# A change to a kernel

A Trainium2 kernel in raw Bass. Each change is traced through the code before it is run; then its result is given, and at the end why.

## The inputs

From the reference program:

~~~python
kernel_name = 'mk_adj_ffn_d1_adj_r2_3ca6a2'
_drawn_inputs = setup_inputs
def setup_inputs(seed: int=0):
    np.random.seed(seed)
    _w = jnp.asarray
    def _rec_inputs():
        import jax
        import jax.numpy as jnp
        _gk = jax.random.key(seed)
        x = -0.0002928 + 1 * jax.random.normal(jax.random.fold_in(_gk, 1), (128, 128, 128), jnp.float32)
        _a = jax.random.bernoulli(jax.random.fold_in(_gk, 2), 0.125, (128, 128))
        adj = _a.astype(jnp.int32)
        return (x, adj)
    x, adj = _rec_inputs()
    def _L0_gnn_setup():
        import jax, jax.numpy as jnp
        import numpy as np
        LEAKY_ALPHA = 0.2
        key = jax.random.key(seed)
        k1, k2, k3, k4 = jax.random.split(key, 4)
        B, N, Fin, Fout = (8, 1024, 128, 128)
        h = jax.random.normal(k1, (B, N, Fin), dtype=jnp.float32)
        adj = jax.random.randint(k2, (N, N), 0, 2, dtype=jnp.int32)
        W = jax.random.normal(k3, (Fin, Fout), dtype=jnp.float32) * (1.414 * (6.0 / (Fin + Fout)) ** 0.5)
        a = jax.random.normal(k4, (2 * Fout, 1), dtype=jnp.float32) * (1.414 * (6.0 / (2 * Fout + 1)) ** 0.5)
        return {'h': h, 'adj': adj, 'W': W, 'a': a}
    _L0_gnn_all = _L0_gnn_setup()
    _L0_gnn_in = {k: v for k, v in _L0_gnn_all.items() if k in ('W', 'a')}
    del _L0_gnn_all
    def _L0_ffn_setup():
        import jax, jax.numpy as jnp
        import numpy as np
        TOP_K = 2
        LN_EPS = 1e-05
        key = jax.random.key(seed)
        ks = jax.random.split(key, 8)
        B, S, D, E, H = (16, 512, 128, 8, 512)
        x = jax.random.normal(ks[0], (B, S, D), dtype=jnp.float32)
        Wr = jax.random.normal(ks[1], (D, E), dtype=jnp.float32) * 0.1
        br = jnp.zeros((E,), dtype=jnp.float32)
        ln_g = jnp.ones((E, D), dtype=jnp.float32)
        ln_b = jnp.zeros((E, D), dtype=jnp.float32)
        W1 = jax.random.normal(ks[2], (E, D, H), dtype=jnp.float32) * (1.0 / np.sqrt(D))
        b1 = jnp.zeros((E, H), dtype=jnp.float32)
        W2 = jax.random.normal(ks[3], (E, H, D), dtype=jnp.float32) * (1.0 / np.sqrt(H))
        b2 = jnp.zeros((E, D), dtype=jnp.float32)
        return {'x': x, 'Wr': Wr, 'br': br, 'ln_g': ln_g, 'ln_b': ln_b, 'W1': W1, 'b1': b1, 'W2': W2, 'b2': b2}
    _L0_ffn_all = _L0_ffn_setup()
    _L0_ffn_in = {k: v for k, v in _L0_ffn_all.items() if k in ('Wr', 'br', 'ln_g', 'ln_b', 'W1', 'b1', 'W2', 'b2')}
    del _L0_ffn_all
    return {'x': x, 'adj': adj, 'L0_gnn_W': _L0_gnn_in['W'], 'L0_gnn_a': _L0_gnn_in['a'], 'L0_ffn_Wr': _L0_ffn_in['Wr'], 'L0_ffn_br': _L0_ffn_in['br'], 'L0_ffn_ln_g': _L0_ffn_in['ln_g'], 'L0_ffn_ln_b': _L0_ffn_in['ln_b'], 'L0_ffn_W1': _L0_ffn_in['W1'], 'L0_ffn_b1': _L0_ffn_in['b1'], 'L0_ffn_W2': _L0_ffn_in['W2'], 'L0_ffn_b2': _L0_ffn_in['b2']}
def setup_inputs(seed=0):
    import zlib
    import numpy as np
    out = dict(_drawn_inputs(seed))
    spreads = {'L0_ffn_br': (0.0, 0.1),
     'L0_ffn_ln_g': (1.0, 0.2),
     'L0_ffn_ln_b': (0.0, 0.286),
     'L0_ffn_b1': (0.0, 0.288),
     'L0_ffn_b2': (0.0, 0.1)}
    factors = {}
    for name, (base, spread) in spreads.items():
        noise = np.random.default_rng([zlib.crc32(name.encode()), seed]).standard_normal(out[name].shape)
        drawn = base * np.exp(spread * noise) if base else spread * noise
        out[name] = jnp.asarray(drawn.astype(out[name].dtype))
    for name, factor in factors.items():
        out[name] = (out[name] * factor).astype(out[name].dtype)
    return out
~~~

## The kernel

This version passes the check below. Parts that the changes do not touch are left out, as marked.

~~~python
import concourse.bass as bass
from concourse import mybir
from contextlib import ExitStack
F32 = mybir.dt.float32
F16 = mybir.dt.float16
BF16 = mybir.dt.bfloat16
I32 = mybir.dt.int32
ALU = mybir.AluOpType
ACT = mybir.ActivationFunctionType
AXX = mybir.AxisListType.X
B, N, D = 128, 128, 128
E, H = 8, 512
HC = H // 128
GB = 4
NG = B // GB
CB = 8
BLK = 4 * GB
PAIRS = 2 * B * N
TP = 512
TC = TP // 128
NT = PAIRS // TP + E
RB, YB = 4, 2
CAP = B * N + TP
META = 4
ROW = D + META
EPS = 1e-5
ROUTE = 20
SLOPE = 0.2
GUESS = float(0x5f3759df)
NEG = -1e30
WS = 64.0
def program(nc, x, adj, W, a, Wr, br, ln_g, ln_b, W1, b1, W2, b2, out):
    ctx = ExitStack()
    with ctx:
        def sb(name, shape, dt=F32):
            return ctx.enter_context(nc.sbuf_tensor(name, shape, dt))
        def sem(name):
            return ctx.enter_context(nc.semaphore(name))
        rows_d = nc.dram_tensor("rows_d", [E * CAP + TP, ROW], I32).ap()
        y_d = nc.dram_tensor("y_d", [PAIRS, D], F32).ap()
        ps = ctx.enter_context(nc.psum_tensor("ps", [128, 8, 512], F32))
        def bank(n):
            return ps[:, n, :].rearrange("p (b d) -> p b d", b=GB)
# ... lines 44 to 46 left out
        ident = sb("ident", [128, 128])
        ident16 = sb("ident16", [128, 128], F16)
        ones_b = sb("ones_b", [128, 128], BF16)
        tri_b = sb("tri_b", [128, 128], BF16)
        ones2 = sb("ones2", [2, 128], F16)
        rev = sb("rev", [128, E])
        ecap = sb("ecap", [128, E])
        ids = sb("ids", [128, B], I32)
        pad = sb("pad", [128, ROW], I32)
        tile_no = sb("tile_no", [128, NT])
        iota_i = sb("iota_i", [128, 2 * E + NT], I32)
        zero8 = sb("zero8", [128, E])
        adj_i = sb("adj_i", [128, 128], I32)
        mask_bias = sb("mask_bias", [128, 128])
        mask_b = sb("mask_b", [128, 128], BF16)
# ... lines 62 to 74 left out
        w_stage = sb("w_stage", [128, 2, H])
        w1h = sb("w1h", [128, E * H], F16)
        w1l = sb("w1l", [128, E * H], F16)
        w2h = sb("w2h", [128, E * H], F16)
        w2l = sb("w2l", [128, E * H], F16)
        b1c = sb("b1c", [128, E * HC])
        b2_f = sb("b2_f", [1, E * D])
        b2_h = sb("b2_h", [1, E * D], F16)
        b2_l = sb("b2_l", [1, E * D], F16)
        b2_hl = sb("b2_hl", [2, E * D], F16)
        arena = sb("arena", [128, 10 * 2 * GB * 128])
        h, hT, wh, e_sc, p, pT, hp, ex, xn, xnT = (
            arena[:, n * 2 * GB * 128:(n + 1) * 2 * GB * 128].rearrange("p (a b d) -> p a b d", a=2, b=GB)
            for n in range(10))
# ... lines 89 to 97 left out
        veps = sb("veps", [128, 2, 3 * GB])
        half_bits = sb("half_bits", [128, 3 * GB], I32)
        guess = sb("guess", [128, 3 * GB])
        root = sb("root", [128, 3 * GB])
# ... lines 102 to 107 left out
        lg = sb("lg", [128, BLK, E])
        lg2 = sb("lg2", [128, BLK, E])
        eq = sb("eq", [128, BLK, E])
        top1 = sb("top1", [128, BLK])
        top2 = sb("top2", [128, BLK])
        pick = sb("pick", [128, 2, BLK])
        oh1 = sb("oh1", [128, BLK, E])
        oh2 = sb("oh2", [128, BLK, E])
        both = sb("both", [128, BLK, E], BF16)
        blk_sum = sb("blk_sum", [128, E])
        seen = sb("seen", [128, E])
        seen_b = sb("seen_b", [128, E], BF16)
        gap = sb("gap", [128, BLK])
        egap = sb("egap", [128, BLK])
        den = sb("den", [128, BLK])
        rk = sb("rk", [128, BLK, E])
        pos = sb("pos", [128, 2, BLK])
        meta = sb("meta", [128, BLK, META])
        row_out = sb("row_out", [128, 4, GB, ROW], I32)
        idx = sb("idx", [128, 2, 2 * GB], I32)
        til_i = sb("til_i", [128, E], I32)
        til = sb("til", [128, E])
        t0 = sb("t0", [128, E + 1])
        jump = sb("jump", [128, E])
        past = sb("past", [128, NT])
        rf = sb("rf", [128, NT])
        ef = sb("ef", [128, NT])
        code = sb("code", [128, NT])
        tabs = sb("tabs", [1, 2 * NT + E], I32)
        row_in = sb("row_in", [128, RB, TC, ROW], I32)
        rT = sb("rT", [128, 2, 2 * TP], F16)
        yw = sb("yw", [128, YB, TC, D])
        is_first = sb("is_first", [128, TC])
        w_sel = sb("w_sel", [128, RB, TC])
        y_idx = sb("y_idx", [128, RB, TC], I32)
        s_const = sem("s_const")
        s_w_rows = sem("s_w_rows")
# ... lines 145 to 191 left out
        s_vq = sem("s_vq")
        s_scales = sem("s_scales")
        s_xn = sem("s_xn")
        s_xn_hi = sem("s_xn_hi")
        s_xn_lo = sem("s_xn_lo")
        s_xT_ps = sem("s_xT_ps")
        s_xT = sem("s_xT")
        s_l_ps = sem("s_l_ps")
        s_l = sem("s_l")
        s_route = sem("s_route")
        s_gap = sem("s_gap")
        s_egap = sem("s_egap")
        s_both = sem("s_both")
        s_seen = sem("s_seen")
        s_rank_ps = sem("s_rank_ps")
        s_rows = sem("s_rows")
        s_cnt_ps = sem("s_cnt_ps")
        s_tab_chain = sem("s_tab_chain")
        s_tab = sem("s_tab")
        s_pads = sem("s_pads")
        s_rT_ps = sem("s_rT_ps")
        s_rT = sem("s_rT")
        s_up_ps = sem("s_up_ps")
        s_gelu = sem("s_gelu")
        s_hid_hi = sem("s_hid_hi")
        s_hid_lo = sem("s_hid_lo")
        s_down_ps = sem("s_down_ps")
        s_yw = sem("s_yw")
        s_c_half = sem("s_c_half")
        s_c_sum = sem("s_c_sum")
        s_stored = sem("s_stored")
        s_scat = [sem(f"s_scat{n}") for n in range(2)]
        s_rows_in = [sem(f"s_rows_in{n}") for n in range(RB)]
        s_y_out = [sem(f"s_y_out{n}") for n in range(YB)]
        s_y_in = [sem(f"s_y_in{n}") for n in range(2)]
        def since(n, first):
            return not isinstance(n, int) or n >= first
        class Chain:
            def __init__(self, eng, sem, base, steps):
                self.eng, self.sem, self.base, self.steps, self.n = eng, sem, base, steps, 0
            def __call__(self, ins):
                self.step(ins)
                self.wait()
            def step(self, ins):
                self.n += 1
                ins.then_inc(self.sem, 1)
            def wait(self):
                self.eng.wait_ge(self.sem, self.base + self.n)
            def end(self):
                assert self.n == self.steps, self.n
        def group(g):
            return not isinstance(g, int) or 0 <= g < NG
        def of(g, b=None):
            return bass.ds(g * GB, GB) if b is None else bass.ds(g * GB + b, 1)
        def x1_of(g, b):
            return x1[:, of(g, b), :].rearrange("p a d -> p (a d)")
        LOOP_A = 8
        TURNS_A = (NG - 4 - LOOP_A) // 4
        def phase_a(eng, slot):
            for s in range(-4, LOOP_A):
                slot(s, s % 4, (s - 5) // 4)
            with eng.Fori(0, TURNS_A) as i:
                for k in range(4):
                    slot(i * 4 + (LOOP_A + k), (LOOP_A + k) % 4, i + (LOOP_A - 4) // 4)
            for s in range(LOOP_A + 4 * TURNS_A, NG + 5):
                slot(s, s % 4, (s - 5) // 4)
        def routes(s, k):
            return k == 1 and not (isinstance(s, int) and s < 5)
        FIRST_B = RB
        TURNS_B = (NT - FIRST_B - 2) // RB
        def phase_b(eng, slot):
            for s in range(-2, FIRST_B):
                slot(s, s % RB)
            with eng.Fori(0, TURNS_B) as i:
                for k in range(RB):
                    slot(i * RB + (FIRST_B + k), k)
            for s in range(FIRST_B + RB * TURNS_B, NT):
                slot(s, s % RB)
        def tile(t):
            return not isinstance(t, int) or 0 <= t < NT
        def ps_rT(q):
            return ps[:, q, :].bitcast(F16)
        ps_up = ps[:, 2:6, :]
        def ps_y(q):
            return ps[:, 6 + q, :].rearrange("p (s d) -> p s d", s=TC)
        def hid(q):
            return arena[:, q * HC * TP:(q + 1) * HC * TP].rearrange("p (c t) -> p c t", c=HC)
        def part_of(n):
            first = 2 * HC * TP + n * HC * TP // 2
            return arena[:, first:first + HC * TP // 2].bitcast(F16).rearrange("p (c t) -> p c t", c=HC)
        def hid_h(q):
            return part_of(2 * q)
        def hid_l(q):
            return part_of(2 * q + 1)
        def y_in(q):
            return (w1h, w1l)[q][:, :].bitcast(F32).rearrange("p (b d) -> p b d", b=CB)
        block = ctx.enter_context(nc.Block())
        @block.sync
        def _(sp):
            xv = x.rearrange("b n d -> n b d")
            def load_x(i):
                if since(i, 1):
                    sp.wait_ge(s_x_in, i * 16)
                v = bass.ds(i * CB, CB)
                sp.dma_start(x1[:, v, :], xv[:, v, :]).then_inc(s_x_in, 16)
            load_x(0)
            load_x(1)
            for dst, src in [(adj_i[:, :], adj), (w_gnn[:, :], W), (wr[:, :], Wr),
# ... lines 300 to 303 left out
                             (b2_f[:, :], b2.rearrange("(o e) d -> o (e d)", o=1))]:
                sp.dma_start(dst, src).then_inc(s_w_rows, 16)
            for n in range(2 * E):
                if n >= 1:
                    sp.wait_ge(s_w_staged, 16 * n)
                if n >= 2:
                    sp.wait_ge(s_w_lo, n - 1)
                if n >= 2 and n % 2 == 0:
                    sp.wait_ge(s_b1_mm, n // 2)
                if n % 2 == 0:
                    src, dst = W1[n // 2], w_stage[:, 0, :]
                else:
                    src = W2[n // 2].rearrange("(c p) d -> p c d", p=128)
                    dst = w_stage[:, 1, :].rearrange("p (c d) -> p c d", c=HC)
                sp.dma_start(dst, src).then_inc(s_w_staged, 16)
                if n in (5, 9):
                    load_x(2 if n == 5 else 3)
            sp.wait_ge(s_b2_parts, 2)
            sp.dma_start(b2_hl[0:1, :], b2_h[:, :]).then_inc(s_b2_moved, 16)
            sp.dma_start(b2_hl[1:2, :], b2_l[:, :]).then_inc(s_b2_moved, 16)
            with sp.Fori(4, B // CB) as i:
                load_x(i)
            sp.wait_ge(s_tab, 1)
            for q in range(2):
                sp.wait_ge(s_scat[q], 128 * (NG // 2))
            no_pair = pad[:, :].rearrange("p (c r) -> p c r", c=1).to_broadcast([128, TP // 128, ROW])
            for e in range(E):
                n_e = sp.value_load(tabs[0:1, 2 * NT + e:2 * NT + e + 1], min_val=0, max_val=B * N)
                sp.dma_start(rows_d[bass.ds(n_e + e * CAP, TP), :].rearrange("(c p) r -> p c r", p=128),
                             no_pair).then_inc(s_pads, 16)
            sp.dma_start(rows_d[E * CAP:E * CAP + TP, :].rearrange("(c p) r -> p c r", p=128),
                         no_pair).then_inc(s_pads, 16)
            sp.wait_ge(s_pads, 16 * (E + 1))
            def load_rows(t, k):
                r = sp.value_load(tabs[0:1, bass.ds(t, 1)], min_val=0, max_val=E * CAP)
                sp.dma_start(row_in[:, k, :, :], rows_d[bass.ds(r, TP), :].rearrange("(c p) r -> p c r", p=128))\
                    .then_inc(s_rows_in[k], 16)
            for k in range(RB):
                load_rows(k, k)
            with sp.Fori(1, NT // RB) as i:
                for k in range(RB):
                    sp.wait_ge(s_sel, i * (3 * RB) + 3 * (k - RB + 1))
                    load_rows(i * RB + k, k)
            for q in range(YB):
                sp.wait_ge(s_y_out[q], 16 * TC * NT // YB)
            yv = y_d.rearrange("(b n k) d -> n b (k d)", n=N, k=2)
            ov = out.rearrange("b n d -> n b d")
            def load_y(c, q):
                sp.dma_start(y_in(q), yv[:, bass.ds(c * CB, CB), :]).then_inc(s_y_in[q], 16)
            def store(c):
                sp.wait_ge(s_c_sum, c + 1)
                v = bass.ds(c * CB, CB)
                sp.dma_start(ov[:, v, :], x1[:, v, :]).then_inc(s_stored, 16)
            for q in range(2):
                load_y(q, q)
            with sp.Fori(0, B // CB // 2 - 1) as i:
                for q in range(2):
                    store(i * 2 + q)
                    load_y(i * 2 + (2 + q), q)
            for q in range(2):
                store(B // CB - 2 + q)
            sp.wait_ge(s_stored, 16 * (B // CB))
        @block.gpsimd
        def _(pool):
            for t, v in ((ident, 0.0), (tri_b, 1.0), (ones_b, 1.0), (ones2, 1.0), (ones_row, 1.0),
                         (seen, 0.0), (zero8, 0.0)):
                pool.memset(t[:, :], v).then_inc(s_const, 1)
            pool.memset(pad[:, 0:D], 0).then_inc(s_const, 1)
            pool.memset(pad[:, D:D + 1].bitcast(F32), PAIRS + 1.0).then_inc(s_const, 1)
            pool.memset(pad[:, D + 1:ROW], 0).then_inc(s_const, 1)
            pool.iota(ids[:, :], pattern=[[2 * N, B]], base=1, channel_multiplier=2).then_inc(s_const, 1)
            pool.iota(iota_i[:, 0:E], pattern=[[-1, E]], base=E, channel_multiplier=0).then_inc(s_const, 1)
            pool.iota(iota_i[:, E:2 * E], pattern=[[CAP, E]], base=0, channel_multiplier=0).then_inc(s_const, 1)
            pool.iota(iota_i[:, 2 * E:], pattern=[[1, NT]], base=0, channel_multiplier=0).then_inc(s_const, 1)
            pool.wait_ge(s_const, 14)
            pool.affine_select(out=ident[:, :], in_=ident[:, :], compare_op=ALU.not_equal, fill=1.0, base=0,
                               pattern=[[-1, 128]], channel_multiplier=1).then_inc(s_const, 1)
            pool.affine_select(out=tri_b[:, :], in_=tri_b[:, :], compare_op=ALU.is_gt, fill=0.0, base=0,
                               pattern=[[1, 128]], channel_multiplier=-1).then_inc(s_const, 1)
            def slot(s, k, j):
                g, q = s - 5, (k - 5) % 2
                if group(g):
                    pool.wait_ge(s_rows, g + 1)
                    pool.nop(nofuse=True)
                    for n in range(2 * GB):
                        pool.indirect_dma_start(
                            rows_d[:, :], bass.IndirectOffsetOnAxis(ap=idx[:, q, n:n + 1], axis=0),
                            row_out[:, (k + 3) % 4, n % GB, :], None).then_inc(s_scat[q], 16)
            phase_a(pool, slot)
            def slot_b(s, k):
                if tile(s) and not (isinstance(s, int) and s < 0):
                    pool.wait_ge(s_yw, s + 1)
                    pool.nop(nofuse=True)
                    for c in range(TC):
                        pool.indirect_dma_start(
                            y_d[:, :],
                            bass.IndirectOffsetOnAxis(ap=y_idx[:, k, c:c + 1], axis=0),
                            yw[:, k % YB, c, :], None, bounds_check=PAIRS - 1,
                            oob_is_err=False).then_inc(s_y_out[k % YB], 16)
            phase_b(pool, slot_b)
        @block.scalar
        def _(act):
            def slot(s, k, j):
                if isinstance(s, int) and 0 <= s + 3 < E:
                    e = s + 3
                    act.wait_ge(s_cols, 2)
# ... lines 410 to 415 left out
                if group(g):
                    act.wait_ge(s_wh_ps, g + 1)
                    if since(g, 2):
                        act.wait_ge(s_att_ps, g - 1)
                    act.copy(wh[:, q, :, :], ps_wh).then_inc(s_wh, 1)
# ... lines 421 to 432 left out
                if group(g):
                    act.wait_ge(s_s_ps, g + 1)
                    if since(g, 2):
                        act.wait_ge(s_leaky, g - 1)
                    act.activation(e_sc[:, q, :, :], ps_s, ACT.Relu, scale=SLOPE - 1.0).then_inc(s_relu, 1)
# ... lines 438 to 457 left out
                if group(g):
                    act.wait_ge(s_scales, g + 1)
                    if since(g, 2):
                        act.wait_ge(s_xT_ps, g - 1)
                        act.wait_ge(s_xn_lo, g - 1)
                    act.nop(nofuse=True)
                    for b in range(GB):
                        last = act.activation(xn[:, q, b, :], x1_of(g, b), ACT.Identity, bias=nbias2[:, q, b:b + 1],
                                              scale=rtot[:, q, b:b + 1])
                    last.then_inc(s_xn, 1)
                g, q = s + 3, (k + 3) % 2
                if group(g):
# ... lines 470 to 481 left out
            def slot_b(s, k):
                t, q = s + 2, k % 2
                if tile(t):
                    act.wait_ge(s_rT_ps, t + 1)
                    if since(t, 2):
                        act.wait_ge(s_up_ps, 2 * t - 2)
                    act.copy(rT[:, q, :], ps_rT(q)).then_inc(s_rT, 1)
                t, q = s + 1, (k + 1) % 2
                if tile(t):
                    e = act.value_load(tabs[0:1, bass.ds(t + NT, 1)], min_val=0, max_val=E - 1)
                    if since(t, 2):
                        act.wait_ge(s_hid_lo, 2 * t - 2)
                    for half in range(2):
                        act.wait_ge(s_up_ps, 2 * t + (half + 1))
                        act.nop(nofuse=True)
                        for c in range(half * HC // 2, (half + 1) * HC // 2):
                            last = act.activation(hid(q)[:, c, :], ps_up[:, c, :], ACT.Gelu,
                                                  bias=b1c[:, bass.ds(e * HC + c, 1)], scale=1.0 / WS)
                        last.then_inc(s_gelu, 1)
                t, q = s, k % 2
                if tile(t):
                    act.wait_ge(s_down_ps, t + 1)
                    act.wait_ge(s_sel, 3 * t + 3)
                    r = k % YB
                    if since(t, YB):
                        act.wait_ge(s_y_out[r], (t - r) * (16 * TC // YB))
                    for c in range(TC):
                        last = act.activation(yw[:, r, c, :], ps_y(q)[:, c, :], ACT.Copy,
                                              scale=w_sel[:, k, c:c + 1])
                    last.then_inc(s_yw, 1)
            phase_b(act, slot_b)
        @block.vector
        def _(dve):
            def spread(ap, shape, dim):
                return ap.unsqueeze(dim).to_broadcast(shape)
            dve.wait_ge(s_const, 16)
# ... lines 518 to 529 left out
            dve.memset(veps[:, :, :], 1.0).then_inc(s_veps_set, 1)
            dve.tensor_scalar(b2_h[:, :], b2_f[:, :], WS, None, ALU.mult).then_inc(s_b2_parts, 1)
            dve.wait_ge(s_b2_parts, 1)
            dve.scalar_tensor_tensor(b2_l[:, :], b2_f[:, :], WS, b2_h[:, :], ALU.mult, ALU.subtract).then_inc(s_b2_parts, 1)
            dve.wait_ge(s_cols_T, 1)
            dve.tensor_copy(cols[:, 0:50], ps[:, 0, 0:50]).then_inc(s_cols, 1)
            dve.wait_ge(s_cols, 1)
            dve.tensor_scalar(g_ws[:, :], cols[:, 32:40], WS, None, ALU.mult).then_inc(s_cols, 1)
            dve.wait_ge(s_wT_T, 1)
            dve.tensor_copy(w_gnnT[:, :], ps[:, 1, 0:128]).then_inc(s_wT, 1)
# ... lines 540 to 545 left out
            def stats(g, q, st, s_stats):
                dve.nop(nofuse=True)
                for b in range(GB):
                    last = dve.bn_stats(st[:, q, b, :], x1_of(g, b))
                last.then_inc(s_stats, 1)
            def mean_variance(g, q, st, mv, s_stats, s_aggr):
                dve.wait_ge(s_stats, g + 1)
                dve.nop(nofuse=True)
                for b in range(GB):
                    last = dve.bn_aggr(mv[:, q, b, :], st[:, q, b, :])
                last.then_inc(s_aggr, 1)
            ALLE = [128, BLK, E]
            def picks(j, c):
                dve.wait_ge(s_l, j * 4 + 4)
                c(dve.tensor_tensor(lg[:, :, :], lg[:, :, :], spread(br_rep[:, :], ALLE, 1), ALU.add))
                for src, top, oh, n in ((lg, top1, oh1, 0), (lg2, top2, oh2, 1)):
                    c(dve.tensor_reduce(top[:, :], src[:, :, :], AXX, ALU.max))
                    c(dve.tensor_tensor(eq[:, :, :], src[:, :, :], spread(top[:, :], ALLE, 2), ALU.is_equal))
                    c(dve.tensor_tensor(eq[:, :, :], eq[:, :, :], spread(rev[:, :], ALLE, 1), ALU.mult))
                    c(dve.tensor_reduce(pick[:, n, :], eq[:, :, :], AXX, ALU.max))
                    c(dve.tensor_tensor(oh[:, :, :], spread(pick[:, n, :], ALLE, 2), spread(rev[:, :], ALLE, 1),
                                        ALU.is_equal))
                    if n == 0:
                        c(dve.scalar_tensor_tensor(lg2[:, :, :], oh1[:, :, :], -3e38, lg[:, :, :], ALU.mult, ALU.add))
                        dve.tensor_copy(seen_b[:, :], seen[:, :]).then_inc(s_seen, 1)
                dve.tensor_tensor(both[:, :, :], oh1[:, :, :], oh2[:, :, :], ALU.add).then_inc(s_both, 1)
                dve.tensor_tensor(gap[:, :], top2[:, :], top1[:, :], ALU.subtract).then_inc(s_gap, 1)
            def places(j, c, k, ids_of):
                dve.wait_ge(s_both, j + 1)
                c(dve.tensor_reduce(blk_sum[:, :], both[:, :, :].rearrange("p b e -> p e b"), AXX, ALU.add))
                dve.tensor_tensor(seen[:, :], seen[:, :], blk_sum[:, :], ALU.add)
                dve.wait_ge(s_egap, j + 1)
                c(dve.tensor_scalar(den[:, :], egap[:, :], 1.0, None, ALU.add))
                c(dve.reciprocal(den[:, :], den[:, :]))
                c(dve.tensor_scalar(den[:, :], den[:, :], 1.0 / WS, None, ALU.mult))
                c(dve.tensor_tensor(meta[:, :, 3], den[:, :], egap[:, :], ALU.mult))
                dve.tensor_tensor(meta[:, :, 2], den[:, :], meta[:, :, 3], ALU.subtract)
                dve.tensor_copy(meta[:, :, 1], pick[:, 0, :])
                dve.tensor_copy(meta[:, :, 0], ids[:, ids_of])
                dve.wait_ge(s_rank_ps, j + 1)
                c(dve.tensor_tensor(rk[:, :, :], ps_r, spread(ecap[:, :], ALLE, 1), ALU.add))
                dve.tensor_tensor(eq[:, :, :], rk[:, :, :], oh1[:, :, :], ALU.mult)
                c(dve.tensor_tensor(lg2[:, :, :], rk[:, :, :], oh2[:, :, :], ALU.mult))
                dve.tensor_reduce(pos[:, 0, :], eq[:, :, :], AXX, ALU.add)
                c(dve.tensor_reduce(pos[:, 1, :], lg2[:, :, :], AXX, ALU.add))
            def rows(g, q, k):
                if since(g, 2):
                    dve.wait_ge(s_scat[q], (g - q) * 64)
                dve.wait_ge(s_xn_lo, g + 1)
                dve.tensor_copy(row_out[:, k, :, D:ROW].bitcast(F32), meta[:, k * GB:(k + 1) * GB, :])
                dve.tensor_copy(idx[:, q, :].rearrange("p (n b) -> p n b", n=2),
                                pos[:, :, k * GB:(k + 1) * GB]).then_inc(s_rows, 1)
            def slot(s, k, j):
                if isinstance(s, int) and 0 <= s + 3 < E:
                    e = s + 3
                    v = slice(e * H, (e + 1) * H)
                    dve.wait_ge(s_w_hi, 2 * e + 1)
                    dve.scalar_tensor_tensor(w1l[:, v], w_stage[:, 0, :], g_ws[:, e:e + 1], w1h[:, v],
                                             ALU.mult, ALU.subtract).then_inc(s_w_lo, 1)
                    dve.wait_ge(s_w_hi, 2 * e + 2)
                    dve.scalar_tensor_tensor(w2l[:, v], w_stage[:, 1, :], WS, w2h[:, v],
                                             ALU.mult, ALU.subtract).then_inc(s_w_lo, 1)
                    if e == E - 1:
                        dve.wait_ge(s_b1_mm, E)
                        dve.tensor_tensor(b1c[:, :], ps[:, 7, 0:E * HC], cols[:, 0:E * HC], ALU.add).then_inc(s_b1c, 1)
                q, q1 = k % 2, (k + 1) % 2
                roots = group(s + 3) or group(s - 1)
                v = veps[:, q1, :]
                if roots:
                    r = Chain(dve, s_root, (s + 3) * 9, 9)
                if group(s):
                    dve.wait_ge(s_p, s + 1)
                    dve.reciprocal(rsm[:, q, :], sm[:, q, :]).then_inc(s_rsm, 1)
                if roots:
                    if group(s + 3):
                        dve.wait_ge(s_veps1, s + 4)
                    if group(s - 1):
                        dve.wait_ge(s_vqe, s)
                    r.step(dve.tensor_scalar(half_bits[:, :], v.bitcast(I32), 1, None, ALU.logical_shift_right))
                if group(s + 1):
                    dve.wait_ge(s_relu, s + 2)
                    if since(s, 1):
                        dve.wait_ge(s_pT_ps, s)
                    dve.tensor_tensor(p[:, q1, :, :], ps_s, e_sc[:, q1, :, :], ALU.add).then_inc(s_leaky, 1)
                if roots:
                    r.wait()
                    r.step(dve.tensor_scalar(guess[:, :].bitcast(I32), half_bits[:, :], -1.0, GUESS, ALU.mult, ALU.add))
                if group(s):
                    dve.wait_ge(s_rsm, s + 1)
# ... lines 635 to 640 left out
                if group(s + 1):
                    dve.wait_ge(s_leaky, s + 2)
                    dve.tensor_reduce(nmx[:, q1, :], p[:, q1, :, :], AXX, ALU.max, negate=True).then_inc(s_nmx, 1)
                if roots:
                    r.wait()
                    r.step(dve.scalar_tensor_tensor(root[:, :], root[:, :], -0.1875, v, ALU.mult, ALU.mult))
                if group(s + 4):
                    dve.wait_ge(s_x_in, (s + 4 - q) * 8 + 16)
                    stats(s + 4, q, st1, s_stats1)
                if roots:
                    r.wait()
                    r.step(dve.scalar_tensor_tensor(root[:, :], root[:, :], 0.5625, guess[:, :], ALU.add, ALU.mult))
                if group(s - 2):
                    dve.wait_ge(s_l_ps, s - 1)
                    dve.tensor_tensor(lg[:, (k + 2) % 4 * GB:((k + 2) % 4 + 1) * GB, :], ps_l,
                                      spread(unsc[:, q, :], [128, GB, E], 2), ALU.mult).then_inc(s_l, 1)
                if roots:
                    r.wait()
                    r.step(dve.tensor_tensor(guess[:, :], root[:, :], root[:, :], ALU.mult))
                if group(s):
                    dve.wait_ge(s_ex, s + 1)
                    dve.scalar_tensor_tensor(x1[:, of(s), :], ex[:, q, :, :], 1.0, x1[:, of(s), :],
                                             ALU.min, ALU.add).then_inc(s_elu, 1)
                if roots:
                    r.wait()
                    r.step(dve.scalar_tensor_tensor(ratio[:, :], guess[:, :], 64 / 9, v, ALU.mult, ALU.mult))
                if group(s + 4):
                    mean_variance(s + 4, q, st1, mv1, s_stats1, s_aggr1)
                if roots:
                    r.wait()
                    r.step(dve.scalar_tensor_tensor(guess[:, :], ratio[:, :], -10 / 3, ratio[:, :], ALU.add, ALU.mult))
                if group(s):
                    dve.wait_ge(s_elu, s + 1)
                    dve.scalar_tensor_tensor(x1[:, of(s), :], hp[:, q, :, :], 0.0, x1[:, of(s), :],
                                             ALU.max, ALU.add).then_inc(s_x1, 1)
                if roots:
                    r.wait()
                    r.step(dve.scalar_tensor_tensor(rinv[:, q1, :], guess[:, :], 5.0, root[:, :], ALU.add, ALU.mult))
                if group(s + 4):
                    dve.wait_ge(s_aggr1, s + 5)
                    dve.tensor_scalar(veps[:, q, 0:GB], mv1[:, q, :, 1], EPS, None, ALU.add).then_inc(s_veps1, 1)
                if roots:
                    r.wait()
                    r.end()
                if group(s + 3):
                    dve.scalar_tensor_tensor(nbias1[:, q1, :], mv1[:, q1, :, 0], -1.0, rinv[:, q1, 0:GB],
                                             ALU.mult, ALU.mult).then_inc(s_nbias1, 1)
                if group(s - 1):
                    dve.tensor_tensor(rtot[:, q1, :], rinv[:, q1, GB:2 * GB], rinv[:, q1, 2 * GB:], ALU.mult).then_inc(s_rtot, 1)
                    dve.tensor_tensor(unsc[:, q1, :], veps[:, q1, 2 * GB:], rinv[:, q1, 2 * GB:], ALU.mult)
                if group(s):
                    dve.wait_ge(s_x1, s + 1)
                    stats(s, q, st2, s_stats2)
                if group(s - 1):
                    dve.wait_ge(s_rtot, s)
                    dve.scalar_tensor_tensor(nbias2[:, q1, :], mv2[:, q1, :, 0], -1.0, rtot[:, q1, :],
                                             ALU.mult, ALU.mult).then_inc(s_scales, 1)
                if routes(s, k):
                    c = Chain(dve, s_route, j * ROUTE, ROUTE)
                    picks(j, c)
                if group(s):
                    mean_variance(s, q, st2, mv2, s_stats2, s_aggr2)
                if group(s - 2):
                    g, kg = s - 2, (k + 2) % 4
                    dve.wait_ge(s_xn, g + 1)
                    if since(g, 4):
                        dve.wait_ge(s_scat[q], (g - q - 2) * 64)
                    hi, lo = (row_out[:, kg, :, n * D // 2:(n + 1) * D // 2].bitcast(F16) for n in range(2))
                    dve.tensor_copy(hi, xn[:, q, :, :]).then_inc(s_xn_hi, 1)
                if group(s):
                    dve.wait_ge(s_aggr2, s + 1)
                    dve.tensor_scalar(veps[:, q, GB:2 * GB], mv2[:, q, :, 1], EPS, None, ALU.add).then_inc(s_veps2, 1)
                if group(s - 2):
                    dve.wait_ge(s_xn_hi, g + 1)
                    dve.tensor_tensor(lo, xn[:, q, :, :], hi, ALU.subtract).then_inc(s_xn_lo, 1)
                if group(s):
                    dve.wait_ge(s_veps2, s + 1)
                    dve.reciprocal(rec2[:, q, :], veps[:, q, GB:2 * GB]).then_inc(s_rec2, 1)
                if routes(s, k):
                    places(j, c, k, bass.ds(j * BLK, BLK))
                    c.end()
                if group(s):
                    dve.wait_ge(s_rec2, s + 1)
                    dve.tensor_tensor(veps[:, q, 2 * GB:], rec2[:, q, :], mv2[:, q, :, 1], ALU.mult).then_inc(s_vq, 1)
                if group(s - 5):
                    rows(s - 5, q1, (k + 3) % 4)
                if group(s):
                    dve.wait_ge(s_vq, s + 1)
                    dve.tensor_scalar(veps[:, q, 2 * GB:], veps[:, q, 2 * GB:], EPS, None, ALU.add).then_inc(s_vqe, 1)
            phase_a(dve, slot)
            c = Chain(dve, s_tab_chain, 0, 33)
            c(dve.tensor_copy(seen_b[:, :], seen[:, :]))
            dve.wait_ge(s_cnt_ps, 1)
            dve.memset(t0[:, 0:1], 0.0)
            dve.tensor_copy(tabs[:, 2 * NT:], ps[0:1, 7, 0:E])
            c(dve.tensor_scalar(til_i[:, :], ps[:, 7, 0:E], TP - 1.0, None, ALU.add))
            c(dve.tensor_scalar(til_i[:, :], til_i[:, :], TP.bit_length() - 1, None, ALU.logical_shift_right))
            c(dve.tensor_copy(til[:, :], til_i[:, :]))
            c(dve.tensor_tensor_scan(t0[:, 1:], til[:, :], zero8[:, :], 0.0, ALU.add, ALU.add))
            c(dve.tensor_scalar(jump[:, :], til[:, :], -float(TP), float(CAP), ALU.mult, ALU.add))
            c(dve.memset(ef[:, :], 0.0))
            c(dve.tensor_scalar(rf[:, :], tile_no[:, :], float(TP), None, ALU.mult))
            for e in range(1, E):
                c(dve.tensor_scalar(past[:, :], tile_no[:, :], t0[:, e:e + 1], None, ALU.is_ge))
                c(dve.tensor_tensor(ef[:, :], ef[:, :], past[:, :], ALU.add))
                c(dve.scalar_tensor_tensor(rf[:, :], past[:, :], jump[:, e - 1:e], rf[:, :], ALU.mult, ALU.add))
            c(dve.tensor_scalar(past[:, :], tile_no[:, :], t0[:, E:E + 1], None, ALU.is_lt))
            c(dve.scalar_tensor_tensor(rf[:, :], rf[:, :], -float(E * CAP), past[:, :], ALU.add, ALU.mult))
            c(dve.tensor_scalar(tabs[:, 0:NT], rf[0:1, :], float(E * CAP), None, ALU.add))
            c(dve.tensor_scalar(code[:, :], ef[:, :], -1.0, float(E), ALU.mult, ALU.add))
            c.end()
            dve.tensor_copy(tabs[:, NT:2 * NT], ef[0:1, :]).then_inc(s_tab, 1)
            def slot_b(s, k):
                t, q, kr = s + 1, (k + 1) % 2, (k + 1) % RB
                if tile(t):
                    meta_in = row_in[:, kr, :, D:ROW].bitcast(F32)
                    dve.wait_ge(s_rT_ps, t + 1)
                    if since(t, RB):
                        dve.wait_ge(s_y_out[kr % YB], (t - kr) * (16 * TC // YB) + (kr // YB + 1 - RB // YB) * 16 * TC)
                    dve.nop(nofuse=True)
                    dve.tensor_scalar(is_first[:, :], meta_in[:, :, 1], code[:, bass.ds(t, 1)], None,
                                      ALU.is_equal).then_inc(s_sel, 1)
                    dve.wait_ge(s_sel, 3 * t + 1)
                    dve.tensor_tensor(y_idx[:, kr, :], meta_in[:, :, 0], is_first[:, :], ALU.subtract)
                    dve.tensor_tensor(w_sel[:, kr, :], meta_in[:, :, 2], is_first[:, :], ALU.mult).then_inc(s_sel, 1)
                    dve.wait_ge(s_sel, 3 * t + 2)
                    dve.tensor_tensor(w_sel[:, kr, :], w_sel[:, kr, :], meta_in[:, :, 3], ALU.add).then_inc(s_sel, 1)
                if tile(t):
                    if since(t, 2):
                        dve.wait_ge(s_down_ps, t - 1)
                    for half in range(2):
                        v = slice(half * HC // 2, (half + 1) * HC // 2)
                        dve.wait_ge(s_gelu, 2 * t + (half + 1))
                        dve.tensor_copy(hid_h(q)[:, v, :], hid(q)[:, v, :]).then_inc(s_hid_hi, 1)
                        dve.wait_ge(s_hid_hi, 2 * t + (half + 1))
                        dve.tensor_tensor(hid_l(q)[:, v, :], hid(q)[:, v, :], hid_h(q)[:, v, :],
                                          ALU.subtract).then_inc(s_hid_lo, 1)
            phase_b(dve, slot_b)
            with dve.Fori(0, B // CB // 2) as i:
# ... lines 780 to 787 left out
        def _(pe):
# ... lines 789 to 797 left out
            def transposes(dst, src, q):
                for b in range(GB):
                    last = pe.transpose(dst[:, b, :], src[:, q, b, :], ident[:, :])
                return last
            def slot(s, k, j):
# ... lines 803 to 846 left out
                if routes(s, k):
# ... lines 848 to 850 left out
                    if not (isinstance(j, int) and j == 0):
                        if since(j, 1):
                            pe.wait_ge(s_route, j * ROUTE)
                    pe.matmul(ps_r, ones_b[:, :], seen_b[:, :].unsqueeze(1).to_broadcast([128, BLK, E]),
                              start=True, stop=False)
# ... lines 856 to 862 left out
                if group(g):
                    pe.wait_ge(s_xn, g + 1)
                    if since(g, 1):
                        pe.wait_ge(s_xT, g)
                    transposes(ps_xT, xn, q).then_inc(s_xT_ps, 1)
                    pe.wait_ge(s_xT, g + 1)
                    if since(g, 1):
# ... lines 870 to 879 left out
            def expert(t, k):
                e = expert_of.get(k)
                if e is None:
                    e = pe.value_load(tabs[0:1, bass.ds(t + NT, 1)], min_val=0, max_val=E - 1)
                expert_of.clear()
                expert_of[k] = e
                return e
            def slot_b(s, k):
                t, q, kr = s + 2, k % 2, (k + 2) % RB
                if tile(t):
                    pe.wait_ge(s_rows_in[kr], (t - kr) * (16 // RB) + 16)
                    if since(t, 2):
                        pe.wait_ge(s_rT, t - 1)
                    for part in range(2):
                        for c in range(TC):
                            n = part * TC + c
                            last = pe.transpose(ps_rT(q)[:, n * 128:(n + 1) * 128],
                                                row_in[:, kr, c, part * (D // 2):(part + 1) * (D // 2)].bitcast(F16), ident16[:, :])
                    last.then_inc(s_rT_ps, 1)
                t, q = s + 1, (k + 1) % 2
                if tile(t):
                    e = expert(t, (k + 1) % RB)
                    pe.wait_ge(s_rT, t + 1)
                    if since(t, 1):
                        pe.wait_ge(s_gelu, 2 * t)
                    for c in range(HC):
                        v = bass.ds(e * H + c * 128, 128)
                        pe.matmul(ps_up[:, c, :], w1h[:, v], rT[:, q, 0:TP], start=True, stop=False)
                        pe.matmul(ps_up[:, c, :], w1h[:, v], rT[:, q, TP:], start=False, stop=False)
                        last = pe.matmul(ps_up[:, c, :], w1l[:, v], rT[:, q, 0:TP], start=False, stop=True)
                        if c % (HC // 2) == HC // 2 - 1:
                            last.then_inc(s_up_ps, 1)
                t, q = s, k % 2
                if tile(t):
                    e = expert(t, k)
                    pe.wait_ge(s_hid_lo, 2 * t + 2)
                    if since(t, 2):
                        pe.wait_ge(s_yw, t - 1)
                    pe.matmul(ps_y(q), ones2[:, :], b2_hl[:, bass.ds(e * D, D)].unsqueeze(1).to_broadcast([2, TC, D]),
                              start=True, stop=False)
                    for c in range(HC):
                        v = bass.ds(e * H + c * D, D)
                        for part, w in ((hid_h, w2h), (hid_l, w2h), (hid_h, w2l)):
                            for n in range(TC):
                                last = pe.matmul(ps_y(q)[:, n, :], part(q)[:, c, n * 128:(n + 1) * 128], w[:, v],
                                                 start=False, stop=c == HC - 1 and w is w2l and n == TC - 1)
                    last.then_inc(s_down_ps, 1)
            phase_b(pe, slot_b)
_INS = ['x', 'adj', 'L0_gnn_W', 'L0_gnn_a', 'L0_ffn_Wr', 'L0_ffn_br', 'L0_ffn_ln_g', 'L0_ffn_ln_b', 'L0_ffn_W1',
        'L0_ffn_b1', 'L0_ffn_W2', 'L0_ffn_b2']
_OUTS = [((B, N, D), 'float32')]
def kernel(**inputs):
# ... lines 932 to 937 left out
    for name in _INS:
        v = _np.ascontiguousarray(inputs[name])
        arrays[f"in_{name}_dram"] = v
        args.append(nc.dram_tensor(f"in_{name}_dram", v.shape, _mybir.dt.from_np(v.dtype), kind="ExternalInput").ap())
    for i, (shape, dtype) in enumerate(_OUTS):
        dt = _mybir.dt.from_np(_np.dtype(dtype))
        args.append(nc.dram_tensor(f"out_{i}_dram", shape, dt, kind="ExternalOutput").ap())
# ... lines 945 to 949 left out
~~~

## The check

Each version is built for the chip and then run in the instruction-level simulator with its race detector on. The run must end, and the outputs must be finite and agree with the reference within bounds. A version can fail by a data race, a semaphore race, a deadlock, NaN or inf, wrong values, a read of memory that it has not written, or a refusal by the build. The simulator fills memory that was never written with NaN and refuses most reads of bytes that still belong to an earlier tile.

## Change 1, to the kernel above

~~~diff
--- before.py
+++ after.py
@@ -24,7 +24,7 @@
 META = 4
 ROW = D + META
 EPS = 1e-5
-ROUTE = 20
+ROUTE = 19
 SLOPE = 0.2
 GUESS = float(0x5f3759df)
 NEG = -1e30
@@ -124,7 +124,7 @@
         pos = sb("pos", [128, 2, BLK])
         meta = sb("meta", [128, BLK, META])
         row_out = sb("row_out", [128, 4, GB, ROW], I32)
-        idx = sb("idx", [128, 2, 2 * GB], I32)
+        idx = sb("idx", [128, 4, 2 * GB], I32)
         til_i = sb("til_i", [128, E], I32)
         til = sb("til", [128, E])
         t0 = sb("t0", [128, E + 1])
@@ -204,6 +204,7 @@
         s_both = sem("s_both")
         s_seen = sem("s_seen")
         s_rank_ps = sem("s_rank_ps")
+        s_pos = sem("s_pos")
         s_rows = sem("s_rows")
         s_cnt_ps = sem("s_cnt_ps")
         s_tab_chain = sem("s_tab_chain")
@@ -383,11 +384,12 @@
             def slot(s, k, j):
                 g, q = s - 5, (k - 5) % 2
                 if group(g):
+                    pool.wait_ge(s_xn_lo, g + 1)
                     pool.wait_ge(s_rows, g + 1)
                     pool.nop(nofuse=True)
                     for n in range(2 * GB):
                         pool.indirect_dma_start(
-                            rows_d[:, :], bass.IndirectOffsetOnAxis(ap=idx[:, q, n:n + 1], axis=0),
+                            rows_d[:, :], bass.IndirectOffsetOnAxis(ap=idx[:, (k + 3) % 4, n:n + 1], axis=0),
                             row_out[:, (k + 3) % 4, n % GB, :], None).then_inc(s_scat[q], 16)
             phase_a(pool, slot)
             def slot_b(s, k):
@@ -587,13 +589,10 @@
                 dve.tensor_tensor(eq[:, :, :], rk[:, :, :], oh1[:, :, :], ALU.mult)
                 c(dve.tensor_tensor(lg2[:, :, :], rk[:, :, :], oh2[:, :, :], ALU.mult))
                 dve.tensor_reduce(pos[:, 0, :], eq[:, :, :], AXX, ALU.add)
-                c(dve.tensor_reduce(pos[:, 1, :], lg2[:, :, :], AXX, ALU.add))
-            def rows(g, q, k):
-                if since(g, 2):
-                    dve.wait_ge(s_scat[q], (g - q) * 64)
-                dve.wait_ge(s_xn_lo, g + 1)
+                dve.tensor_reduce(pos[:, 1, :], lg2[:, :, :], AXX, ALU.add).then_inc(s_pos, 1)
+            def rows(k):
                 dve.tensor_copy(row_out[:, k, :, D:ROW].bitcast(F32), meta[:, k * GB:(k + 1) * GB, :])
-                dve.tensor_copy(idx[:, q, :].rearrange("p (n b) -> p n b", n=2),
+                dve.tensor_copy(idx[:, k, :].rearrange("p (n b) -> p n b", n=2),
                                 pos[:, :, k * GB:(k + 1) * GB]).then_inc(s_rows, 1)
             def slot(s, k, j):
                 if isinstance(s, int) and 0 <= s + 3 < E:
@@ -609,6 +608,8 @@
                         dve.wait_ge(s_b1_mm, E)
                         dve.tensor_tensor(b1c[:, :], ps[:, 7, 0:E * HC], cols[:, 0:E * HC], ALU.add).then_inc(s_b1c, 1)
                 q, q1 = k % 2, (k + 1) % 2
+                if group(s - 5) and k != 1:
+                    rows((k + 3) % 4)
                 roots = group(s + 3) or group(s - 1)
                 v = veps[:, q1, :]
                 if roots:
@@ -654,6 +655,13 @@
                     dve.wait_ge(s_l_ps, s - 1)
                     dve.tensor_tensor(lg[:, (k + 2) % 4 * GB:((k + 2) % 4 + 1) * GB, :], ps_l,
                                       spread(unsc[:, q, :], [128, GB, E], 2), ALU.mult).then_inc(s_l, 1)
+                g, kg = s - 3, (k + 1) % 4
+                if group(g):
+                    dve.wait_ge(s_xn, g + 1)
+                    if since(g, 4):
+                        dve.wait_ge(s_scat[q1], (g - q1 - 2) * 64)
+                    hi, lo = (row_out[:, kg, :, n * D // 2:(n + 1) * D // 2].bitcast(F16) for n in range(2))
+                    dve.tensor_copy(hi, xn[:, q1, :, :]).then_inc(s_xn_hi, 1)
                 if roots:
                     r.wait()
                     r.step(dve.tensor_tensor(guess[:, :], root[:, :], root[:, :], ALU.mult))
@@ -661,6 +669,9 @@
                     dve.wait_ge(s_ex, s + 1)
                     dve.scalar_tensor_tensor(x1[:, of(s), :], ex[:, q, :, :], 1.0, x1[:, of(s), :],
                                              ALU.min, ALU.add).then_inc(s_elu, 1)
+                if group(g):
+                    dve.wait_ge(s_xn_hi, g + 1)
+                    dve.tensor_tensor(lo, xn[:, q1, :, :], hi, ALU.subtract).then_inc(s_xn_lo, 1)
                 if roots:
                     r.wait()
                     r.step(dve.scalar_tensor_tensor(ratio[:, :], guess[:, :], 64 / 9, v, ALU.mult, ALU.mult))
@@ -700,19 +711,9 @@
                     picks(j, c)
                 if group(s):
                     mean_variance(s, q, st2, mv2, s_stats2, s_aggr2)
-                if group(s - 2):
-                    g, kg = s - 2, (k + 2) % 4
-                    dve.wait_ge(s_xn, g + 1)
-                    if since(g, 4):
-                        dve.wait_ge(s_scat[q], (g - q - 2) * 64)
-                    hi, lo = (row_out[:, kg, :, n * D // 2:(n + 1) * D // 2].bitcast(F16) for n in range(2))
-                    dve.tensor_copy(hi, xn[:, q, :, :]).then_inc(s_xn_hi, 1)
                 if group(s):
                     dve.wait_ge(s_aggr2, s + 1)
                     dve.tensor_scalar(veps[:, q, GB:2 * GB], mv2[:, q, :, 1], EPS, None, ALU.add).then_inc(s_veps2, 1)
-                if group(s - 2):
-                    dve.wait_ge(s_xn_hi, g + 1)
-                    dve.tensor_tensor(lo, xn[:, q, :, :], hi, ALU.subtract).then_inc(s_xn_lo, 1)
                 if group(s):
                     dve.wait_ge(s_veps2, s + 1)
                     dve.reciprocal(rec2[:, q, :], veps[:, q, GB:2 * GB]).then_inc(s_rec2, 1)
@@ -722,8 +723,9 @@
                 if group(s):
                     dve.wait_ge(s_rec2, s + 1)
                     dve.tensor_tensor(veps[:, q, 2 * GB:], rec2[:, q, :], mv2[:, q, :, 1], ALU.mult).then_inc(s_vq, 1)
-                if group(s - 5):
-                    rows(s - 5, q1, (k + 3) % 4)
+                if group(s - 5) and k == 1:
+                    dve.wait_ge(s_pos, j + 1)
+                    rows((k + 3) % 4)
                 if group(s):
                     dve.wait_ge(s_vq, s + 1)
                     dve.tensor_scalar(veps[:, q, 2 * GB:], veps[:, q, 2 * GB:], EPS, None, ALU.add).then_inc(s_vqe, 1)
~~~

### Trace

1. Diff, in order.
 - `ROUTE` goes from 20 to 19. It feeds the `Chain` base and PE's `s_route` wait.
 - `idx` grows from 2 to 4 slots, adding 64 bytes per partition.
 - New semaphore `s_pos`.
 - Pool gains `wait_ge(s_xn_lo, g + 1)` and reads `idx` slot `(k + 3) % 4`.
 - The last `pos` reduce increments `s_pos`, not `s_route`.
 - `rows` loses its `s_scat[q]` and `s_xn_lo` waits.
 - `rows` moves to the slot's start for k != 1. For k == 1 it stays late, behind `s_pos`.
 - The hi/lo split moves from group s-2 to group s-3, and earlier within the slot.

2. Does the count of 19 hold? In `picks` there is 1 step for `lg`, 5 for each of two picks, and 1 for `lg2`: 12. In `places` there are `blk_sum`, three on `den`, `meta[..3]`, `rk` and `lg2`: 7. The total is 19, so `c.end()` holds. PE's `wait_ge(s_route, j * ROUTE)` for j = 1 asks for 19. Step 18 is the `rk` read of `ps_r`, so that PSUM read is covered. Other uses of `s_route` in the left-out PE lines are not visible.

3. Are `pos` and `meta` ready for `rows`? Block j covers groups 4j..4j+3, at slots 4j+5..4j+8 with k = 1, 2, 3, 0. Slot `(k+3)%4` gives 0, 1, 2, 3. At s = 5, j = 0, `dve.wait_ge(s_pos, j + 1)` asks for 1. It comes from the last reduce, queued after the `meta` writes and the other `pos` reduce on VectorE's strict FIFO. Slots 6, 7 and 8 follow that wait on the same queue. The next write of `pos` is in slot 9, after chained steps that follow `rows(3)` of slot 8. At the end, s = 33 gives j = 7 and s = 36 has k = 0. No read comes early.

4. Is the hi/lo split addressed correctly? At s = 3: g = 0, kg = (3+1)%4 = 0, q1 = 0. At s = 7: g = 4, kg = 0, q1 = 0. At s = 8: g = 5, kg = 1, q1 = 1. In each case `kg` equals g mod 4 and `q1` equals g mod 2. `g`, `hi` and `lo` are not reassigned between the copy and the subtract, and `s_xn_hi` stands between them. The fp16 views and operands are those used before.

5. Could the later split deadlock with ScalarE? ScalarE's `xn` for group g waits for `s_xn_lo >= g - 1`, the lo of g-2, which is now in DVE slot g+1. `s_scales` for g is also incremented in DVE slot g+1, after that lo. Lo(g-2) itself needs `xn` of g-2, made from scales of slot g-1. No cycle appears in the printed waits.

6. Pool used to learn through `rows` that the lo half was written. It now waits itself: `pool.wait_ge(s_xn_lo, g + 1)`. Lo(g) is issued in slot g+3 and `rows(g)` in slot g+5, so both halves and the meta columns are complete before the scatter. That removed wait is replaced.

7. The other removed wait was `dve.wait_ge(s_scat[q], (g - q) * 64)`. Each group posts 8 x 16 = 128 on its parity's semaphore, so the value meant "all through group g-2 have landed". It protected the two-slot `idx`. With four slots, reuse is by group g-4, and the split's wait `(g - q1 - 2) * 64` runs in slot g+3, before `rows(g)` in slot g+5. At g = 4 it asks for 128, which as a total is group 0's full count. The arithmetic fits the new depth.

8. Does 128 on `s_scat[0]` still mean that group 0 landed? The removed wait had a second effect: group g was released to Pool only once group g-2 had finished, so two groups never shared the semaphore in flight. By the new order:
 - s = 5, k = 1: `rows(0)` late in the slot, and Pool issues group 0 (8 DMAs on `s_scat[0]`).
 - s = 6, k = 2: `rows(1)` for group 1, on `s_scat[1]`.
 - s = 7, k = 3: `rows(2)` at the slot's start releases group 2, also on `s_scat[0]`. Later in that slot comes `dve.wait_ge(s_scat[0], 128)` for g = 4.

 Pool's waits for group 2 are `s_xn_lo >= 3` (lo of slot 5) and `s_rows >= 3`. Neither depends on group 0's DMAs. `since(g, 4)` is false for g < 4, so no earlier DVE wait looked at `s_scat[0]` either.

9. Might the queue order the DMAs? The Trainium skill's DMA page says that a DMA's 16 engines finish independently, and that two DMAs in flight on one semaphore can fill a count before the earlier one has landed. It asks for one semaphore per in-flight slot. Issuing from Pool in order therefore does not make the first 128 increments those of group 0. If group 2's increments contribute, the `hi` copy of group 4 overwrites `row_out[:, 0]` while group 0 may still be read from it.

10. Does it recur? At s = 8, `rows` for group 3 releases `s_scat[1]` increments before the wait for 128 (group 1), and group 1 was released at s = 6. In a middle turn, s = 15 (k = 3), g = 12: group 10 is released first, then the wait asks for 640, meant as through group 8. For k == 1 the split's wait precedes `rows`, so those slots are ordered; k = 2, 3 and 0 are not. SP's final `wait_ge(s_scat[q], 128 * (NG // 2))` asks for the full 2048 and stays unambiguous.

11. Contrast within the kernel: `load_x` waits for `s_x_in` at `i * 16` before each new load, and ScalarE waits on `s_y_out[r]` before releasing the next tile of that parity. Both keep one batch in flight where a partial count is awaited. The scatter no longer does.

12. Weighing: counts, indices, RAW orders and the deadlock check close. The open fault is the wait on `s_scat[q1]` that increments of groups g-4 and g-2 can meet, first at slot 7. It is structural and independent of actual timing, so a detector of ambiguous waits should report it; the possible overwrite of `row_out` is its consequence. The doubt is whether the checker treats Pool's DMA queue as finishing in order. The forecast is a semaphore race.

Verdict before the run: it fails with a semaphore race (chance of passing: 24 in 100).

### Result

The version failed with a semaphore race.

~~~text
SemaphoreRace: DVE (I-3596) waits for semaphore $181 s_scat0 >= 128, which can be met by Pool (I-524) (incremented it to 16), Pool (I-527) (incremented it to 32), Pool (I-530) (incremented it to 48), Pool (I-533) (incremented it to 64), Pool (I-536) (incremented it to 80), Pool (I-539) (incremented it to 96), Pool (I-542) (incremented it to 112), Pool (I-545) (incremented it to 128) and also by Pool (I-578) (incremented it to 144), Pool (I-581) (incremented it to 160), Pool (I-584) (incremented it to 176), Pool (I-587) (incremented it to 192), Pool (I-590) (incremented it to 208), Pool (I-593) (incremented it to 224), Pool (I-596) (incremented it to 240), Pool (I-599) (incremented it to 256): on hardware the wait may pass after either.
~~~

## Trying a fix

Step 8 found it, and step 10 its recurrence: `s_scat0 >= 128` is the DVE wait before group 4's hi copy; Pool I-524 to I-545 are group 0, I-578 to I-599 group 2. The repair needs one scatter semaphore per `row_out` slot, keeping the earlier release.

~~~diff
--- before.py
+++ after.py
@@ -222,5 +222,5 @@
         s_c_sum = sem("s_c_sum")
         s_stored = sem("s_stored")
-        s_scat = [sem(f"s_scat{n}") for n in range(2)]
+        s_scat = [sem(f"s_scat{n}") for n in range(4)]
         s_rows_in = [sem(f"s_rows_in{n}") for n in range(RB)]
         s_y_out = [sem(f"s_y_out{n}") for n in range(YB)]
@@ -326,6 +326,6 @@
                 load_x(i)
             sp.wait_ge(s_tab, 1)
-            for q in range(2):
-                sp.wait_ge(s_scat[q], 128 * (NG // 2))
+            for q in range(4):
+                sp.wait_ge(s_scat[q], 128 * (NG // 4))
             no_pair = pad[:, :].rearrange("p (c r) -> p c r", c=1).to_broadcast([128, TP // 128, ROW])
             for e in range(E):
@@ -383,5 +383,5 @@
                                pattern=[[1, 128]], channel_multiplier=-1).then_inc(s_const, 1)
             def slot(s, k, j):
-                g, q = s - 5, (k - 5) % 2
+                g, q = s - 5, (k - 5) % 4
                 if group(g):
                     pool.wait_ge(s_xn_lo, g + 1)
@@ -660,5 +660,5 @@
                     dve.wait_ge(s_xn, g + 1)
                     if since(g, 4):
-                        dve.wait_ge(s_scat[q1], (g - q1 - 2) * 64)
+                        dve.wait_ge(s_scat[kg], (g - kg) * 32)
                     hi, lo = (row_out[:, kg, :, n * D // 2:(n + 1) * D // 2].bitcast(F16) for n in range(2))
                     dve.tensor_copy(hi, xn[:, q1, :, :]).then_inc(s_xn_hi, 1)
~~~

Group g now shares a semaphore only with g-4 and g+4. DVE waits for `(g - kg) * 32`, 128 per earlier group in that slot, before the lo increment that lets Pool issue g, so no later batch can meet the wait. SP asks for 1024 on each of four semaphores, eight groups apiece. The risks are two more semaphores, a left-out use of `s_scat`, or a fault the early stop hid; the printed orders show none. Chance of passing: 88 in 100.

The patched version passed the check.

The run confirms that the four semaphores cure the fault; by the diff, they add no order beyond what the wait must give. It was not run on a chip. The early release of `rows` and the four-slot `idx` stay, at the price of two semaphores. One statement of the forecast is too narrow: "only with g-4 and g+4". A semaphore serves every group with the same g mod 4, eight in all. "Needs one scatter semaphore per `row_out` slot" is too strict: with three, group g-4 would share with g-1, which is released in slot g+4, after the wait in slot g+3 (not tried).

## Why change 1 failed

An increment that a wait does not count is safe if ordered after the wait or after the counted increments; the checker's message rests on this rule, and group 2's had neither order. Before the change group 2 had both: the split's wait for group 4 stood in slot 6, ahead of the `rows` call for group 2 in slot 7, and the `s_scat[q]` wait in `rows` put group 2 after group 0's increments. The change removed the wait in `rows` and also put the release of group 2 ahead of the split's wait.

A chip is exposed too: the Trainium skill's DMA page reports stale reads from a shared count on trn2; here `row_out` rows still being read could be overwritten (not run).

The trace in hindsight. The forecast was right, and step 8 decided it. Recounted: 12 + 7 = 19 chain steps, 640 at g = 12 as five even groups of 128, and 2048 as SP's total in the failing version.

One side remark is too wide, step 11: "before each new load". `load_x(0)` has no wait, since `since(i, 1)` is false there; nothing rests on it.

The result settles step 12's doubt: the checker does not take Pool's DMA queue as finishing in order. Steps 2 and 5 could not see the left-out PE and ScalarE lines, and both limit themselves to what is printed; the patched version passed with those parts of the change in place. The overwrite in step 9 was not run.

To carry over. When a change removes a wait that held back the next DMA batch, or moves that batch's release ahead of a wait, check each remaining partial-count wait on that semaphore for a second batch now able to be in flight. A batch that such a wait does not count must be ordered after the wait or after the counted increments, or use another semaphore; buffer depth alone does not decide it, since `row_out` had four slots and two semaphores in the kernel that passed before the change.
